# A change to a kernel

A Trainium2 kernel in raw Bass. Each change is traced through the code before it is run; then its result is given, and at the end why.

## The inputs

From the reference program:

~~~python
kernel_name = 'mk_prb_d2_jaxref_r8_d1d3a8'
~~~

The reference program's inputs, by name, type and shape:

~~~text
L0_attn_x: float32 [4, 1024, 128]
L0_attn_WQ: float32 [128, 128]
L0_attn_WK: float32 [128, 128]
L0_attn_WO: float32 [128, 128]
L0_attn_Winv: float32 [128, 128]
L0_attn_U_b: float32 [128, 64]
L0_attn_V_b: float32 [128, 64]
L0_attn_W_b: float32 [128, 64]
L0_attn_bias_b: float32 [128]
L0_attn_U_t: float32 [128, 64]
L0_attn_V_t: float32 [128, 64]
L0_attn_W_t: float32 [128, 64]
L0_attn_X_t: float32 [128, 64]
L0_attn_bias_t: float32 [128]
L0_attn_alpha_bi: float32 []
L0_attn_alpha_tri: float32 []
L0_ffn_W1: float32 [8, 128, 512]
L0_ffn_b1: float32 [8, 512]
L0_ffn_W2: float32 [8, 256, 128]
L0_ffn_b2: float32 [8, 128]
L0_ffn_Wr: float32 [128, 8]
L0_ffn_br: float32 [8]
L1_attn_c_attn_w: float32 [128, 384]
L1_attn_c_attn_b: float32 [384]
L1_attn_c_proj_w: float32 [128, 128]
L1_attn_c_proj_b: float32 [128]
L1_ffn_w_freq_real: float32 [128, 128]
L1_ffn_w_freq_imag: float32 [128, 128]
L1_ffn_bias: float32 [128]
~~~

## The kernel

This version passes the check below. Parts that the changes do not touch are left out, as marked.

~~~python
from contextlib import ExitStack
import numpy as np
import concourse.bass as bass
from concourse import mybir
F32 = mybir.dt.float32
F32R = mybir.dt.float32r
ALU = mybir.AluOpType
ACT = mybir.ActivationFunctionType
AX = mybir.AxisListType
B, T, D, R = 4, 1024, 128, 64
P = 128
NT = B * T // P
TB = T // P
C = 512
NC = B * T // C
E, HF = 8, 256
NH, HD = 16, 8
HG = 4
ST = 4
NS = T // ST
KW = NS + P
MASK = -10000.0
FAR = -1.0e38
EPS = 1e-5
KQ = 3 * HD
KM = KQ + 2
WEIGHTS = ["WQ", "WK", "WO", "Winv"]
THIN = ["U_b", "V_b", "W_b", "U_t", "V_t", "W_t", "X_t"]
class Chain:
    def __init__(self, eng, sem):
        self.eng, self.sem, self.n, self.turn, self.count = eng, sem, 0, None, 0
    def loop(self, turn, count):
        self.turn, self.count, self.at = turn, count, self.n
    def done(self, turns):
        assert self.n - self.at == self.count, (self.n - self.at, self.count)
        self.n, self.turn = self.at + turns * self.count, None
    def __call__(self, ins):
        self.n += 1
        ins.then_inc(self.sem, 1)
        self.eng.wait_ge(self.sem, self.n if self.turn is None else self.turn * self.count + self.n)
MISC = "XVKMYTUF"
MB = (2, 7)
N_LOADS = 32
PARTS = (2, 0, 1)
def layer1_steps():
    def turn(last):
        steps = []
        for g in range(HG):
            side = not (last and g == HG - 1)
            nb, ng = (g + 1) // HG, (g + 1) % HG
            done = 0
            for i in range(24):
                upto = min(32, max(0, (i - 3) * 2)) if side else 0
                more = [("A", nb, ng, j) for j in range(done, upto)]
                done = upto
                steps.append(("S", 0, g, i))
                steps += more
                if i >= 7 and i % 4 == 3:
                    steps += [("P", 0, g, j) for j in range(i - 7, i - 3)]
                if i == 15:
                    steps.append(("O", 0, g, 0))
                if i == 18:
                    steps.append(("T", 0, g, 0))
                if g and i == 4:
                    steps.append(("T", 0, g - 1, 1))
                if side and i < 4:
                    steps.append(("K", nb, ng, i))
                if side and i == 21:
                    steps += [("N", nb, ng, 0), ("M", nb, ng, 0)]
                if g == HG - 2 and i in (8, 11):
                    steps.append(("Y", 0, 0, int(i > 8)))
                if g == HG - 2 and not last and i in (14, 17):
                    steps.append(("X", 1, 0, int(i > 14)))
                if g == HG - 1 and i in (19, 22):
                    steps.append(("UF"[i > 19], 0, 0, 0))
            steps += [("P", 0, g, j) for j in range(20, 24)] + [("O", 0, g, 1)]
        tail = [("T", 0, HG - 1, 1), ("U", 0, 0, 1), ("F", 0, 0, 1)]
        if not last:
            v = [("V", 1, 0, js) for js in ((0, 3), (3, 6), (6, 8), (8, 10))]
            return steps + v[:2] + tail[:1] + v[2:3] + tail[1:2] + v[3:] + tail[2:]
        return steps + tail
    first = [("X", 0, 0, 0), ("X", 0, 0, 1)] + [("V", 0, 0, js) for js in ((0, 4), (4, 8), (8, 10))]
    first += [("K", 0, 0, i) for i in range(4)] + [("A", 0, 0, i) for i in range(32)]
    return first + [("N", 0, 0, 0), ("M", 0, 0, 0)], turn(False), turn(True)
class Walk:
    def __init__(self):
        self.before, self.per = dict.fromkeys(KINDS, 0), dict.fromkeys(KINDS, 0)
        self.turn = 0
        self.batch = 0
    def no(self, kind):
        return self.turn * self.per[kind] + self.before[kind]
    def misc(self):
        return sum(self.before[k] for k in MISC) % 2
    def misc_no(self):
        return self.turn * sum(self.per[k] for k in MISC) + sum(self.before[k] for k in MISC)
    def misc_fills(self):
        return self.turn * (sum(self.per[k] for k in MISC) // 2) + sum(self.before[k] for k in MISC) // 2
    def take(self, steps, do):
        for step in steps:
            do(self, *step)
            self.before[step[0]] += 1
    def run(self, eng, do):
        first, turn, last = layer1_steps()
        self.take(first, do)
        start, per = dict(self.before), {k: sum(s[0] == k for s in turn) for k in KINDS}
        assert sum(start[k] for k in MISC) % 2 == 0 and sum(per[k] for k in MISC) % 2 == 0
        with eng.Fori(0, B - 1) as b:
            self.turn, self.batch, self.per = b, b, per
            self.take(turn, do)
        self.turn, self.batch = 0, B - 1
        self.before = {k: start[k] + (B - 1) * per[k] for k in KINDS}
        self.take(last, do)
KINDS = "XVKANMSPOTUYF"
def build(nc, a, out):
    x_d = a["L0_attn_x"].rearrange("b (t p) d -> p (b t) d", p=P)
    out_d = out.rearrange("b (t p) d -> b p t d", p=P)
    with ExitStack() as ctx:
        def sb(name, shape, dt=F32, scope=ctx):
            return scope.enter_context(nc.sbuf_tensor(name, shape, dt))
        def sem(name):
            return ctx.enter_context(nc.semaphore(name))
        bank = [ctx.enter_context(nc.psum_tensor(f"bank{i}", [P, C], F32)) for i in range(8)]
# ... lines 123 to 131 left out
        MEAN, RSTD = 0, 1
# ... lines 133 to 137 left out
        G = sb("G", [P, D])
# ... lines 139 to 141 left out
        b2a = sb("b2a", [E + 1, D])
        Wr = sb("Wr", [P, E])
        brb = sb("brb", [P, E])
        gs = sb("gs", [P, 4, NT])
        desc = sb("desc", [P, E])
        w9 = sb("w9", [P, NT, E + 1])
        w9T = routing_a[0:E + 1, :]
        cw = sb("cw", [P, 3 * D])
        cb = sb("cb", [1, 3 * D])
        wrep = sb("wrep", [P, 2, NH, 32])
        brep = sb("brep", [1, 2, NH, 32])
        bqk = sb("bqk", [P, 2, HG])
        lowm = sb("lowm", [P, 2])
        bvb = sb("bvb", [P, D])
        cproj = sb("cproj", [P, D])
        bias2 = sb("bias2", [2, D])
        mask1 = routing_a[:, 0:TB * KW].rearrange("p (t k) -> p t k", t=TB)
        mstr = sb("mstr", [P, C])
        mloc = sb("mloc", [P, P])
        mstr_r = sb("mstr_r", [P, C], F32R)
        mloc_r = sb("mloc_r", [P, P], F32R)
        maskc = sb("maskc", [P, 2])
        NV = (2 + TB) * NH * (HD + 1)
        vaug = tokens_a[:, 0:NV].rearrange("p (j h e) -> p j h e", h=NH, e=HD + 1)
        qz = sb("qz", [P, 2, 4, T], F32R)
        junk = routing_a[:, TB * KW:(TB + 2) * KW].rearrange("p (t k) -> p t k", t=2)
        rd = sb("rd", [P, 2, 16])
        mx = sb("mx", [P, 2, 4, TB])
        nm = sb("nm", [P, 4, 2, TB])
        nmr = sb("nmr", [P, 4, TB], F32R)
        mT = sb("mT", [TB * 8, P], F32R)
        pT = tokens_a[:, NV:NV + 8 * C].rearrange("p (u q) -> p u q", u=8)
        onum = tokens_a[:, NV + 8 * C:NV + 10 * C].rearrange("p (u q) -> p u q", u=2)
        on = weights_a[:, 0:TB * D].rearrange("p (t d) -> p t d", t=TB)
        oT = weights_a[:, TB * D:TB * D + T].rearrange("p (u q) -> p u q", u=2)
        yo = weights_a[:, 2 * T:2 * T + 2 * C].rearrange("p (u t d) -> p u t d", u=2, t=4)
        layer0 = ExitStack()
        rcount = sb("rcount", [P, T], scope=layer0)
        w = {n: sb("w_" + n, [P, D], scope=layer0) for n in WEIGHTS}
        vb_t = sb("rq", [P, 3 * R], scope=layer0)
        wb_t = sb("rk", [P, 3 * R], scope=layer0)
        ub2 = sb("ub2", [P, 2 * R], scope=layer0)
        ut = sb("ut", [P, R], scope=layer0)
        LQ = sb("LQ", [P, 3 * R], scope=layer0)
        LK = sb("LK", [P, 4 * R], scope=layer0)
        UB = sb("UB", [P, D], scope=layer0)
        UT = sb("UT", [R, D], scope=layer0)
# ... lines 189 to 204 left out
        xn2T = sb("xn2T", [P, T])
        kt = sb("kt", [P, 2, C])
        hp = sb("hp", [P, 2, C], F32R)
        qs = sb("qs", [P, T], F32R)
        ks = sb("ks", [P, 2, T], F32R)
# ... lines 210 to 223 left out
        w9c_ready = sem("w9c_ready")
        m_ps, m_used = sem("m_ps"), [sem("m_used0"), sem("m_used1")]
        kt_ready, hp_ready, qk_ready = sem("kt_ready"), sem("hp_ready"), sem("qk_ready")
        a_ps, a_used = sem("a_ps"), sem("a_used")
        q_rows, qz_clear = sem("q_rows"), sem("qz_clear")
        n_part, n_ready, m_rows = sem("n_part"), sem("n_ready"), sem("m_rows")
        s_ps, p_ready, p_used = sem("s_ps"), sem("p_ready"), sem("p_used")
        on_ready, rd_ready, o_clear = sem("on_ready"), sem("rd_ready"), sem("o_clear")
# ... lines 232 to 234 left out
        def misc_full(eng, w):
            eng.wait_ge(m_ps, w.misc_no() + 1)
        def misc_read(eng, w):
            eng.wait_ge(m_used[w.misc()], w.misc_fills() + 2)
        @block.sync
        def _(sp):
            for b in range(B):
                sp.dma_start(x[:, b * TB:(b + 1) * TB, :], x_d[:, b * TB:(b + 1) * TB, :]).then_inc(x_in[b], 16)
            sp.dma_start(W1[:, :, :], a["L0_ffn_W1"].rearrange("e d h -> d e h")).then_inc(w1_in, 16)
            for k in range(2):
                sp.dma_start(W2[:, :, k, :], a["L0_ffn_W2"][:, k * P:(k + 1) * P, :].rearrange("e p d -> p e d")).then_inc(w1_in, 16)
            sp.dma_start(b1[:, :, :], a["L0_ffn_b1"]).then_inc(w1_in, 16)
            def layer1(w, kind, ahead, g, i):
                if kind == "K" and i == 1:
                    sp.wait_ge(qk_ready, w.no("K") + 3)
                    for r in range(4):
                        rows = slice(32 * r, 32 * r + 32)
                        sp.dma_start(qz[rows, g % 2, r, :].bitcast(F32), qs[rows, :].bitcast(F32)).then_inc(q_rows, 16)
                elif kind == "M":
                    misc_read(sp, w)
                    for r in range(4):
                        for s in range(2):
                            row = r * 2 * TB + s * TB
                            sp.dma_start(qz[32 * r + KQ + s:32 * r + KQ + s + 1, g % 2, r, :].bitcast(F32),
                                         mT[row:row + TB, :].bitcast(F32)).then_inc(m_rows, 16)
                elif kind == "F":
                    misc_read(sp, w)
                    sp.dma_start(out_d[bass.ds(w.batch, 1), :, 4 * i:4 * i + 4, :].rearrange("a p t d -> (a p) t d"),
                                 yo[:, i, :, :]).then_inc(out_done[i], 16)
            sp.wait_ge(qz_clear, 1)
            Walk().run(sp, layer1)
            for k in range(2):
                sp.wait_ge(out_done[k], 16 * (B + 1))
        @block.scalar
        def _(act):
            act.sem_inc(r_act, 2)
            act.sem_inc(xT_used, 2)
# ... lines 272 to 276 left out
            loads += [(vb_t[:, 0:R], a["L0_attn_V_b"]), (vb_t[:, 2 * R:3 * R], a["L0_attn_V_t"]),
# ... lines 278 to 289 left out
                      (bvb[:, :], a["L1_attn_c_attn_b"][2 * D:3 * D].partition_broadcast(P)),
                      (lowm[:, :], a["low_rows"]), (rcount[:, :], a["rcount"].partition_broadcast(P)),
                      (desc[:, :], a["desc"].partition_broadcast(P)), (ident[:, :], a["ident"]),
                      (cproj[:, :], a["L1_attn_c_proj_w"]),
# ... lines 294 to 296 left out
            for dst, src in loads:
                act.dma_start(dst, src).then_inc(w_in, 16)
            def root(n):
                act.wait_ge(var_ready, n)
                nc.scalar.activation(ln[:, 2, :], ln[:, 1, :], ACT.Sqrt).then_inc(sq_ready, 1)
            def xT_out(dst, turn, g):
                act.wait_ge(xT_done, turn * 2 + g + 3)
                nc.scalar.activation(dst, bank[g][:, :], ACT.Copy).then_inc(xT_used, 1)
            root(1)
            with act.Fori(0, NC // 2) as i:
# ... lines 307 to 319 left out
            with act.Fori(0, NC) as c:
# ... lines 321 to 326 left out
                for e in range(E):
                    for j in range(2):
                        u = 2 * e + j
                        act.wait_ge(h_ps, c * 2 * E + u + 1)
                        act.wait_ge(h_used, c * 2 * E + u + 1)
                        nc.scalar.activation(sil[:, u % 2, :], bank[2 * (u % 2)][:, :], ACT.Silu,
                                             bias=b1[:, j, e:e + 1]).then_inc(sil_ready, 1)
            root(2)
            def layer1(w, kind, ahead, g, i):
                if kind in "XU":
                    misc_full(act, w)
                    dst = xn2T[:, i * C:(i + 1) * C] if kind == "X" else oT[:, i, :]
                    nc.scalar.activation(dst, bank[MB[w.misc()]][:, :], ACT.Copy).then_inc(m_used[w.misc()], 1)
                elif kind == "K":
                    misc_full(act, w)
                    act.wait_ge(qk_ready, w.no("K") + 1)
                    nc.scalar.activation(kt[:, w.before["K"] % 2, :], bank[MB[w.misc()]][:, :], ACT.Identity,
                                         bias=bqk[:, i // 2, g:g + 1]).then_inc(m_used[w.misc()], 1)
                elif kind == "M":
                    misc_full(act, w)
                    act.wait_ge(m_rows, w.no("M") * 128 + 128)
                    nc.scalar.activation(mT[:, :], bank[MB[w.misc()]][0:8 * TB, 0:P],
                                         ACT.Copy).then_inc(m_used[w.misc()], 1)
                elif kind == "S":
                    u = w.before["S"]
                    act.wait_ge(s_ps, w.no("S") + 1)
                    act.wait_ge(p_used, w.no("S") + 1)
                    later = (PARTS[i % 12 // 4], i // 12) == (1, 0)
                    nc.scalar.activation(pT[:, u % 8, :], bank[3 + u % 3][:, :], ACT.Exp,
                                         bias=maskc[:, 0:1] if later else 0.0).then_inc(p_ready, 1)
                elif kind == "O":
                    act.wait_ge(p_used, w.no("P") + 8)
                    nc.scalar.activation(onum[:, i, :], bank[6][:, :], ACT.Copy).then_inc(on_ready, 1)
            Walk().run(act, layer1)
        @block.gpsimd
        def _(pool):
            pool.sem_inc(yw_used, 2)
            pool.sem_inc(qk_ready, 2)
            pool.sem_inc(m_rows, 128)
            pool.sem_inc(q_rows, 64)
            link = Chain(pool, g_chain)
            nc.gpsimd.memset(ones[:, :], 1.0)
            nc.gpsimd.memset(qz[:, :, :, :].bitcast(F32), 0.0).then_inc(qz_clear, 1)
            nc.gpsimd.memset(maskc[:, :], MASK)
            nc.gpsimd.memset(w9[:, :, 0:1], 1.0)
            nc.gpsimd.memset(mstr[:, :], 0.0)
            link(nc.gpsimd.memset(mloc[:, :], 0.0))
            nc.gpsimd.memset(wrep[:, :, :, :], 0.0)
            nc.gpsimd.memset(brep[:, :, :, :], 0.0)
            nc.gpsimd.affine_select(out=mstr[:, :], in_=mstr[:, :], compare_op=ALU.is_ge, fill=MASK,
                                    base=-(ST - 1), pattern=[[1, C]], channel_multiplier=-ST)
            link(nc.gpsimd.affine_select(out=mloc[:, :], in_=mloc[:, :], compare_op=ALU.is_ge, fill=MASK,
                                         base=0, pattern=[[1, P]], channel_multiplier=-1))
            for lo, other in ((0, 64), (64, 0)):
                last = nc.gpsimd.memset(mloc[lo:lo + 64, other:other + 64], FAR)
            link(last)
            link(nc.gpsimd.memset(brep[:, 1, :, KQ:KM], 1.0))
            pool.sem_inc(g_const, 1)
            pool.wait_ge(w_in, 16 * N_LOADS)
            scale = float(np.float32(1) / np.sqrt(np.float32(HD)))
            for src, dst in ((cw, wrep), (cb, brep)):
                for s in range(3):
                    for k in range(2):
                        last = nc.gpsimd.tensor_scalar(dst[:, k, :, s * HD:(s + 1) * HD],
                                                       src[:, k * D:(k + 1) * D].rearrange("p (h e) -> p h e", h=NH),
                                                       scale if k == 0 else 1.0, None, ALU.mult)
            last.then_inc(g_const, 1)
            for b in range(B):
                pool.wait_ge(z_sum, b + 1)
                nc.gpsimd.tensor_tensor(z[:, b * T:(b + 1) * T], z[:, b * T:(b + 1) * T], rcount[:, :],
                                        ALU.mult).then_inc(z_ready, 1)
            pool.wait_ge(w9T_ready, NC)
            with pool.Fori(0, NC) as c:
                pool.wait_ge(r_dve, c * 4 + 4)
                nc.gpsimd.tensor_copy(w9c[:, :], w9T[:, bass.ds(c * C, C)]).then_inc(w9c_ready, 1)
                pool.wait_ge(r_dve, c * 4 + 8)
                for e in range(E):
                    pool.wait_ge(y_used, c * E + e + 3)
                    pool.wait_ge(yw_used, c * E + e + 2)
                    pool.sem_inc(apart, 1)
                    xs = x[:, bass.ds(c * 4, 4), :]
                    nc.gpsimd.tensor_tensor(xs, xs, yw[:, e % 2, :, :], ALU.add).then_inc(yw_used, 1)
            nc.gpsimd.memset(vaug[:, :, :, HD:HD + 1], 1.0)
            link(nc.gpsimd.memset(mask1, 0.0))
            nc.gpsimd.affine_select(out=mask1[:, :, 0:NS], in_=mask1[:, :, 0:NS], compare_op=ALU.is_ge, fill=MASK,
                                    base=-(ST - 1), pattern=[[P, TB], [-ST, NS]], channel_multiplier=1)
            last = nc.gpsimd.affine_select(out=mask1[:, :, NS:KW], in_=mask1[:, :, NS:KW], compare_op=ALU.is_ge, fill=MASK,
                                           base=0, pattern=[[0, TB], [-1, P]], channel_multiplier=1)
            link(last)
            for lo, other in ((0, 64), (64, 0)):
                last = nc.gpsimd.memset(mask1[lo:lo + 64, :, NS + other:NS + other + 64], FAR)
            last.then_inc(g_const, 1)
            def layer1(w, kind, ahead, g, i):
                if kind == "K":
                    k, n = i // 2, w.before["K"] % 2
                    misc_read(pool, w)
                    pool.sem_inc(apart, 1)
                    nc.gpsimd.tensor_scalar(hp[:, n, :], kt[:, n, :], lowm[:, k:k + 1], None,
                                            ALU.mult).then_inc(hp_ready, 1)
                    pool.wait_ge(hp_ready, w.no("K") + 1)
                    dst = ks[:, g % 2, :] if k else qs
                    if i == 0:
                        pool.wait_ge(q_rows, w.no("M") * 64 + 64)
                        pool.sem_inc(apart, 1)
                    nc.gpsimd.tensor_tensor(dst[:, (i % 2) * C:(i % 2 + 1) * C], kt[:, n, :],
                                            hp[:, n, :].bitcast(F32), ALU.subtract).then_inc(qk_ready, 1)
            Walk().run(pool, layer1)
        @block.vector
        def _(dve):
            dve.sem_inc(r_dve, 4)
            dve.sem_inc(h_used, 2)
            dve.sem_inc(y_used, 2)
            dve.sem_inc(a_used, 2)
            dve.sem_inc(m_used[0], 1)
            dve.sem_inc(m_used[1], 1)
            link = Chain(dve, d_chain)
            V = nc.vector
            def layer_norm(turn):
                even, odd = stats[:, :, 1], stats[:, :, 4]
                mean, var, sd, s0, s1, rstd = (ln[:, k, :] for k in (0, 1, 2, 3, 4, 5))
                V.tensor_tensor(s0, even, odd, ALU.add)
                V.tensor_tensor(s1, even, odd, ALU.subtract)
                link(V.tensor_tensor(var, stats[:, :, 2], stats[:, :, 5], ALU.add))
                V.tensor_scalar(mean, s0, 0.5, None, ALU.mult)
                V.tensor_scalar(var, var, 1.0 / D, EPS, ALU.mult, ALU.add)
                link(V.tensor_tensor(s1, s1, s1, ALU.mult))
                V.scalar_tensor_tensor(out=var, in0=s1, scalar=0.25, in1=var, op0=ALU.mult, op1=ALU.add).then_inc(var_ready, 1)
                dve.wait_ge(sq_ready, turn)
                link(V.reciprocal(rstd, sd))
                link(V.tensor_tensor(s0, rstd, rstd, ALU.mult))
# ... lines 457 to 459 left out
            def normalise(tile, g):
                for t in range(4):
                    last = V.tensor_scalar(xst[:, g, t, :], x[:, tile(4 * g + t), :].rearrange("p a d -> p (a d)"),
                                           ln[:, 0, tile(4 * g + t)], ln[:, 5, tile(4 * g + t)],
                                           ALU.subtract, ALU.mult)
                last.then_inc(xn_ready, 1)
            for b in range(B):
                dve.wait_ge(x_in[b], 16)
                with dve.Fori(0, TB) as t:
                    V.bn_stats(stats[:, bass.ds(t + b * TB, 1), :].rearrange("p a s -> p (a s)"),
                               x[:, bass.ds(t + b * TB, 1), :].rearrange("p a d -> p (a d)"))
            link(V.memset(al[:, 2:3], 1.0))
            layer_norm(1)
# ... lines 473 to 479 left out
            V.tensor_copy(woT[:, :], bank[2][:, 2 * R:2 * R + D])
            V.tensor_scalar(aT[:, :, :], bank[3][:, 0:2 * D].rearrange("p (k n) -> p k n", k=2), 1.0 / D, None, ALU.mult)
            V.tensor_copy(al[R:2 * R, 2:3], al[R:2 * R, 0:1])
            link(V.scalar_tensor_tensor(out=bb[:, 2:3], in0=bb[:, 0:1], scalar=al[:, 0:1], in1=bb[:, 0:1],
# ... lines 484 to 486 left out
            dve.wait_ge(g_const, 1)
            dve.wait_ge(xT_used, NC + 2)
            for b in range(B):
                V.tensor_tensor_scan(z[:, b * T:(b + 1) * T], ones[:, :], xnT[:, b * T:(b + 1) * T], 0.0,
                                     ALU.mult, ALU.add).then_inc(z_sum, 1)
            dve.wait_ge(set2, 1)
            V.tensor_copy(LQ[:, :], bank[4][:, 0:3 * R])
            V.tensor_copy(LK[:, 0:3 * R], bank[4][:, 3 * R:6 * R])
            V.tensor_copy(G[:, :], bank[4][:, 6 * R:8 * R])
            V.tensor_scalar(UB[:, :], bank[5][:, 0:D], al[:, 2:3], None, ALU.mult)
            V.tensor_scalar(UT[:, :], bank[5][0:R, D:2 * D], al[0:R, 1:2], None, ALU.mult)
            V.tensor_copy(b2a[0:1, :], bank[5][0:1, 2 * D:3 * D])
            V.tensor_copy(bqk[:, :, :], bank[5][:, 3 * D:3 * D + 8].rearrange("p (k g) -> p k g", k=2)).then_inc(set2_sb, 1)
            dve.wait_ge(lg_ps, 1)
            wide = [P, NT, E]
            link(V.tensor_tensor(lg[:, :, :], bank[0][:, 0:NT * E].rearrange("p (t e) -> p t e", t=NT),
                                 brb[:, :].unsqueeze(1).broadcast_to(wide), ALU.add))
            def top(logits, hot, best, tmp):
                link(V.tensor_reduce(best, logits, AX.X, ALU.max))
                link(V.tensor_tensor(hot, logits, best.unsqueeze(2).broadcast_to(wide), ALU.is_equal))
                link(V.tensor_tensor(hot, hot, desc[:, :].unsqueeze(1).broadcast_to(wide), ALU.mult))
                link(V.tensor_reduce(tmp, hot, AX.X, ALU.max))
                link(V.tensor_tensor(hot, hot, tmp.unsqueeze(2).broadcast_to(wide), ALU.is_equal))
            top(lg[:, :, :], gt[:, 0, :, :], gs[:, 0, :], gs[:, 3, :])
            link(V.scalar_tensor_tensor(out=gt[:, 1, :, :], in0=gt[:, 0, :, :], scalar=-3.0e38, in1=lg[:, :, :],
# ... lines 512 to 514 left out
            dve.wait_ge(exp_ready, 1)
            link(V.tensor_scalar(gs[:, 0, :], gs[:, 3, :], 1.0, None, ALU.add))
            link(V.reciprocal(gs[:, 1, :], gs[:, 0, :]))
            link(V.tensor_tensor(gs[:, 2, :], gs[:, 3, :], gs[:, 1, :], ALU.mult))
# ... lines 519 to 521 left out
            with dve.Fori(0, NC) as c:
                xs = x[:, bass.ds(c * 4, 4), :]
                def weigh(e):
                    dve.wait_ge(y_ps, c * E + e + 1)
                    dve.wait_ge(yw_used, c * E + e + 1)
                    V.tensor_tensor(yw[:, e % 2, :, :], bank[4 + e % 2][:, :].rearrange("p (t d) -> p t d", t=4),
                                    w9[:, bass.ds(c * 4, 4), e + 1:e + 2].broadcast_to([P, 4, D]),
                                    ALU.mult).then_inc(y_used, 1)
# ... lines 530 to 537 left out
                for e in range(E):
# ... lines 539 to 544 left out
                    if e == 0:
                        dve.wait_ge(r_ps, c * 5 + 5)
                        V.tensor_tensor(xs, xs, bank[7][:, :].rearrange("p (t d) -> p t d", t=4),
                                        ALU.add).then_inc(r_dve, 1)
                    else:
                        weigh(e - 1)
                weigh(E - 1)
# ... lines 552 to 560 left out
            def layer1(w, kind, ahead, g, i):
                if kind == "X":
                    normalise(lambda t: bass.ds((w.batch + ahead) * TB + t, 1), i)
                    return
                if kind in "VTYF":
                    misc_full(dve, w)
                if kind in MISC:
                    misc, used = bank[MB[w.misc()]], m_used[w.misc()]
                if kind == "V":
                    lo, hi = i
                    V.tensor_tensor(vaug[:, lo:hi, :, 0:HD],
                                    misc[:, 0:(hi - lo) * D].rearrange("p (j h e) -> p j h e", h=NH, e=HD),
                                    bvb[:, :].rearrange("p (h e) -> p h e", h=NH).unsqueeze(1)
                                    .broadcast_to([P, hi - lo, NH, HD]), ALU.add).then_inc(used, 1)
                elif kind == "A":
                    u = w.before["A"]
                    t, r = divmod(i, 4)
                    dve.wait_ge(a_ps, w.no("A") + 1)
                    dve.sem_inc(apart, 1)
                    V.tensor_tensor_reduce(junk[:, u % 2, :], bank[u % 2][:, 0:KW], mask1[:, t, :], 1.0, -3.0e38,
                                           ALU.add, ALU.max, mx[:, g % 2, r, t:t + 1]).then_inc(a_used, 1)
                elif kind == "N":
                    dve.wait_ge(a_used, w.no("A") + 2)
                    V.tensor_scalar(nmr[:, :, :], mx[:, g % 2, :, :], -1.0, None, ALU.mult).then_inc(n_part, 1)
                    dve.wait_ge(n_part, w.no("N") + 1)
                    V.tensor_copy(nm[:, :, 0, :], nmr[:, :, :].bitcast(F32))
                    V.scalar_tensor_tensor(out=nm[:, :, 1, :], in0=mx[:, g % 2, :, :], scalar=-1.0,
                                           in1=nmr[:, :, :].bitcast(F32), op0=ALU.mult,
                                           op1=ALU.subtract).then_inc(n_ready, 1)
                elif kind == "T":
                    sums = misc[:, :].rearrange("p (t r e) -> p t r e", t=4, r=4)
                    inv = rd[:, i, :].rearrange("p (t r e) -> p t r e", t=4, e=1)
                    V.reciprocal(inv, sums[:, :, :, HD:HD + 1]).then_inc(rd_ready, 1)
                    dve.wait_ge(rd_ready, w.no("T") + 1)
                    V.tensor_tensor(on[:, 4 * i:4 * i + 4, g * 32:(g + 1) * 32].rearrange("p t (r e) -> p t r e", r=4),
                                    sums[:, :, :, 0:HD], inv.broadcast_to([P, 4, 4, HD]), ALU.mult).then_inc(used, 1)
                elif kind == "Y":
                    xs = x[:, bass.ds(w.batch * TB + 4 * i, 4), :]
                    V.tensor_tensor(xs, xs, misc[:, :].rearrange("p (t d) -> p t d", t=4), ALU.add).then_inc(used, 1)
                    y_done[i] = (used, w.misc_fills() + 2)
                elif kind == "F":
                    dve.wait_ge(*y_done[i])
                    dve.wait_ge(out_done[i], w.batch * 16 + 16)
                    V.tensor_tensor(yo[:, i, :, :], x[:, bass.ds(w.batch * TB + 4 * i, 4), :],
                                    misc[:, :].rearrange("p (t d) -> p t d", t=4), ALU.add).then_inc(used, 1)
            Walk().run(dve, layer1)
        @block.tensor
        def _(pe):
            pe.sem_inc(xT_done, 2)
            pe.sem_inc(p_used, 8)
            def transposes(turn, g):
                pe.wait_ge(xn_ready, turn * 2 + g + 1)
                pe.wait_ge(xT_used, turn * 2 + g + 1)
                for t in range(4):
                    last = pe.transpose(bank[g][:, t * P:(t + 1) * P], xst[:, g, t, :], ident[:, :])
                last.then_inc(xT_done, 1)
            def mm(o, l, r_, first=True, last=True, **k):
                return pe.matmul(o, l, r_, start=first, stop=last, **k)
            pe.wait_ge(w_in, 16 * N_LOADS)
            cos, sin, nsin = (dft[:, k, :] for k in range(3))
# ... lines 621 to 661 left out
                def hidden(e):
                    for j in range(2):
                        u = 2 * e + j
                        pe.wait_ge(h_used, c * 2 * E + u + 1)
                        for half in range(2):
                            last = mm(bank[2 * (u % 2) + half][:, :], W1[:, e, half * HF + j * P:half * HF + (j + 1) * P], xc)
                        last.then_inc(h_ps, 1)
                def down(e):
                    pe.wait_ge(h_used, c * 2 * E + 2 * e + 4)
                    pe.wait_ge(y_used, c * E + e + 1)
                    for t in range(4):
                        for j in range(2):
                            last = mm(bank[4 + e % 2][:, t * P:(t + 1) * P], actT[:, e % 2, j, t * P:(t + 1) * P],
                                      W2[:, e, j, :], j == 0, j == 1)
                    last.then_inc(y_ps, 1)
# ... lines 677 to 704 left out
            def layer1(w, kind, ahead, g, i):
                tiles = [slice(k * P, (k + 1) * P) for k in range(4)]
                if kind in MISC:
                    pe.wait_ge(m_used[w.misc()], w.misc_fills() + 1)
                    o = bank[MB[w.misc()]]
                if kind in "VKF":
                    for bank_of, fills in pending:
                        if bank_of != w.misc():
                            pe.wait_ge(m_used[bank_of], fills)
                    pending.clear()
                if kind == "X":
                    pe.wait_ge(xn_ready, w.no("X") + NC + 1)
                    for k in range(4):
                        last = pe.transpose(o[:, tiles[k]], xst[:, i, k, :], ident[:, :])
                    last.then_inc(m_ps, 1)
                    pending.append((w.misc(), w.misc_fills() + 2))
                elif kind == "V":
                    for k, j in enumerate(range(*i)):
                        rows = xn2T[:, ST - 1 + C * j:C * (j + 1):ST] if j < 2 else xn2T[:, (j - 2) * P:(j - 1) * P]
                        last = mm(o[:, tiles[k]], rows, cw[:, 2 * D:3 * D])
                    last.then_inc(m_ps, 1)
                elif kind == "K":
                    mm(o[:, :], wrep[:, i // 2, 4 * g:4 * g + 4, :].rearrange("p h e -> p (h e)"),
                       xn2T[:, (i % 2) * C:(i % 2 + 1) * C]).then_inc(m_ps, 1)
                elif kind == "A":
                    u = w.before["A"]
                    t, r = divmod(i, 4)
                    if i == 0:
                        pe.wait_ge(qk_ready, w.no("K") + 2)
                        pe.wait_ge(q_rows, w.no("M") * 64 + 128)
                    pe.wait_ge(a_used, w.no("A") + 1)
                    q = qz[:, g % 2, r, t * P:(t + 1) * P]
                    mm(bank[u % 2][:, 0:NS], q, ks[:, g % 2, ST - 1:T:ST])
                    mm(bank[u % 2][:, NS:KW], q, ks[:, g % 2, t * P:(t + 1) * P]).then_inc(a_ps, 1)
                elif kind == "M":
                    pe.wait_ge(n_ready, w.no("N"))
                    pe.sem_inc(apart, 1)
                    pe.transpose(o[0:8 * TB, 0:P], nm[:, :, :, :].rearrange("p r s t -> p (r s t)"),
                                 ident[:, :]).then_inc(m_ps, 1)
                elif kind == "S":
                    u = w.before["S"]
                    qc, r, part = i // 12, i % 4, PARTS[i % 12 // 4]
                    if i == 0:
                        pe.wait_ge(m_rows, w.no("M") * 128 + 128)
                    pe.wait_ge(p_ready, w.no("S") + 1)
                    o = bank[3 + u % 3]
                    q = qz[:, g % 2, r, qc * C:(qc + 1) * C]
                    if part < 2:
                        keys = ks[:, g % 2, ST - 1 + C * part:C * (part + 1):ST]
                        last = mm(o[:, :], keys, q, True, part != qc)
                        if part == qc:
                            last = mm(o[:, :], identr[:, :], mstr_r[:, :], False, True)
                    else:
                        for j, s in enumerate(tiles):
                            mm(o[:, s], ks[:, g % 2, qc * C + j * P:qc * C + (j + 1) * P], q[:, s],
                               j == 0, False, skip_group_check=True)
                        last = mm(o[:, :].rearrange("p (t k) -> p t k", t=4), identr[:, :],
# ... lines 762 to 764 left out
                elif kind == "P":
                    u = w.before["P"]
                    qc, r, part = i // 12, i % 4, PARTS[i % 12 // 4]
                    pe.wait_ge(p_ready, w.no("P") + 4)
                    if i % 12 == 0:
                        pe.wait_ge(on_ready, w.no("O") + 1)
                    o = bank[6][32 * r:32 * r + HD + 1, :]
                    if part < 2:
                        last = mm(o, vaug[:, part, 4 * g + r, :], pT[:, u % 8, :], False, part == 1,
                                  skip_group_check=True)
                    else:
                        for j, s in enumerate(tiles):
                            last = mm(o[:, s], vaug[:, 2 + 4 * qc + j, 4 * g + r, :], pT[:, u % 8, s],
                                      j == 0, False, skip_group_check=True)
                    last.then_inc(p_used, 1)
                elif kind == "T":
                    pe.wait_ge(on_ready, w.no("O") + 1)
                    for s in tiles:
                        last = pe.transpose(o[:, s], onum[:, i, s], ident[:, :])
                    last.then_inc(m_ps, 1)
                    attended[i] = (w.misc(), w.misc_fills() + 2)
                elif kind == "U":
                    bank_of, fills = attended[i]
                    if bank_of != w.misc():
                        pe.wait_ge(m_used[bank_of], fills)
                    for k, s in enumerate(tiles):
                        last = pe.transpose(o[:, s], on[:, 4 * i + k, :], ident[:, :])
# ... lines 792 to 804 left out
INS = """L0_attn_x L0_attn_WQ L0_attn_WK L0_attn_WO L0_attn_Winv L0_attn_U_b L0_attn_V_b L0_attn_W_b L0_attn_bias_b
# ... lines 806 to 808 left out
def constants():
    k = np.arange(D)
    angle = 2.0 * np.pi * ((k[:, None] * k[None, :]) % D) / D
    low = np.zeros((P, 2))
    low[:, 0] = k % 32 // HD == 2
    low[:, 1] = k % 32 // HD == 1
    made = {"dft": np.stack([np.cos(angle), np.sin(angle), -np.sin(angle)], 1), "low_rows": low,
            "rcount": 1.0 / np.arange(1, T + 1), "desc": np.arange(E, 0, -1), "ident": np.eye(P)}
    return {n: np.ascontiguousarray(v, np.float32) for n, v in made.items()}
def kernel(**inputs):
# ... lines 819 to 829 left out
    for name, v in arrays.items():
        args[name[:-5]] = nc.dram_tensor(name, v.shape, mybir.dt.from_np(v.dtype), kind="ExternalInput").ap()
    out = nc.dram_tensor("out_dram", (B, T, D), F32, kind="ExternalOutput").ap()
# ... lines 833 to 836 left out
~~~

## The check

Each version is built for the chip and then run in the instruction-level simulator with its race detector on. The run must end, and the outputs must be finite and agree with the reference within bounds. A version can fail by a data race, a semaphore race, a deadlock, NaN or inf, wrong values, a read of memory that it has not written, or a refusal by the build. The simulator fills memory that was never written with NaN and refuses most reads of bytes that still belong to an earlier tile.

## Change 1, to the kernel above

~~~diff
--- before.py
+++ after.py
@@ -44,28 +44,35 @@
 PARTS = (2, 0, 1)
 def layer1_steps():
     def turn(last):
-        steps = []
+        steps, n_a = [], 24
         for g in range(HG):
             side = not (last and g == HG - 1)
             nb, ng = (g + 1) // HG, (g + 1) % HG
-            done = 0
             for i in range(24):
-                upto = min(32, max(0, (i - 3) * 2)) if side else 0
-                more = [("A", nb, ng, j) for j in range(done, upto)]
-                done = upto
+                more = []
+                while n_a < 32 and (n_a - 24) * 3 < (i + 1) * 4:
+                    more.append(("A", 0, g, n_a))
+                    n_a += 1
+                if i == 6 and side:
+                    n_a = 0
+                while i >= 6 and side and n_a < 24 and n_a * 3 < (i - 5) * 4:
+                    more.append(("A", nb, ng, n_a))
+                    n_a += 1
                 steps.append(("S", 0, g, i))
                 steps += more
                 if i >= 7 and i % 4 == 3:
                     steps += [("P", 0, g, j) for j in range(i - 7, i - 3)]
                 if i == 15:
                     steps.append(("O", 0, g, 0))
-                if i == 18:
+                if i == 20:
                     steps.append(("T", 0, g, 0))
                 if g and i == 4:
                     steps.append(("T", 0, g - 1, 1))
                 if side and i < 4:
                     steps.append(("K", nb, ng, i))
-                if side and i == 21:
+                if i == 6:
+                    steps += [("N", 0, g, 1), ("M", 0, g, 1)]
+                if side and i == 18:
                     steps += [("N", nb, ng, 0), ("M", nb, ng, 0)]
                 if g == HG - 2 and i in (8, 11):
                     steps.append(("Y", 0, 0, int(i > 8)))
@@ -80,15 +87,16 @@
             return steps + v[:2] + tail[:1] + v[2:3] + tail[1:2] + v[3:] + tail[2:]
         return steps + tail
     first = [("X", 0, 0, 0), ("X", 0, 0, 1)] + [("V", 0, 0, js) for js in ((0, 4), (4, 8), (8, 10))]
-    first += [("K", 0, 0, i) for i in range(4)] + [("A", 0, 0, i) for i in range(32)]
+    first += [("K", 0, 0, i) for i in range(4)] + [("A", 0, 0, i) for i in range(24)]
     return first + [("N", 0, 0, 0), ("M", 0, 0, 0)], turn(False), turn(True)
 class Walk:
     def __init__(self):
         self.before, self.per = dict.fromkeys(KINDS, 0), dict.fromkeys(KINDS, 0)
         self.turn = 0
         self.batch = 0
-    def no(self, kind):
-        return self.turn * self.per[kind] + self.before[kind]
+    def no(self, kind, of=1):
+        assert self.per[kind] % of == 0 and self.before[kind] % of == 0
+        return self.turn * (self.per[kind] // of) + self.before[kind] // of
     def misc(self):
         return sum(self.before[k] for k in MISC) % 2
     def misc_no(self):
@@ -151,6 +159,7 @@
         wrep = sb("wrep", [P, 2, NH, 32])
         brep = sb("brep", [1, 2, NH, 32])
         bqk = sb("bqk", [P, 2, HG])
+        bqk_low = sb("bqk_low", [P, 2, HG])
         lowm = sb("lowm", [P, 2])
         bvb = sb("bvb", [P, D])
         cproj = sb("cproj", [P, D])
@@ -167,9 +176,9 @@
         junk = routing_a[:, TB * KW:(TB + 2) * KW].rearrange("p (t k) -> p t k", t=2)
         rd = sb("rd", [P, 2, 16])
         mx = sb("mx", [P, 2, 4, TB])
-        nm = sb("nm", [P, 4, 2, TB])
-        nmr = sb("nmr", [P, 4, TB], F32R)
-        mT = sb("mT", [TB * 8, P], F32R)
+        nm = sb("nm", [P, 2, 4, 2, TB // 2])
+        nmr = sb("nmr", [P, 4, TB // 2], F32R)
+        mT = sb("mT", [4 * TB, 2, P], F32R)
         pT = tokens_a[:, NV:NV + 8 * C].rearrange("p (u q) -> p u q", u=8)
         onum = tokens_a[:, NV + 8 * C:NV + 10 * C].rearrange("p (u q) -> p u q", u=2)
         on = weights_a[:, 0:TB * D].rearrange("p (t d) -> p t d", t=TB)
@@ -254,9 +263,9 @@
                     misc_read(sp, w)
                     for r in range(4):
                         for s in range(2):
-                            row = r * 2 * TB + s * TB
-                            sp.dma_start(qz[32 * r + KQ + s:32 * r + KQ + s + 1, g % 2, r, :].bitcast(F32),
-                                         mT[row:row + TB, :].bitcast(F32)).then_inc(m_rows, 16)
+                            row = (r * 2 + s) * TB // 2
+                            sp.dma_start(qz[32 * r + KQ + s:32 * r + KQ + s + 1, g % 2, r, i * C:(i + 1) * C].bitcast(F32),
+                                         mT[row:row + TB // 2, i, :].bitcast(F32)).then_inc(m_rows, 16)
                 elif kind == "F":
                     misc_read(sp, w)
                     sp.dma_start(out_d[bass.ds(w.batch, 1), :, 4 * i:4 * i + 4, :].rearrange("a p t d -> (a p) t d"),
@@ -340,12 +349,15 @@
                 elif kind == "K":
                     misc_full(act, w)
                     act.wait_ge(qk_ready, w.no("K") + 1)
-                    nc.scalar.activation(kt[:, w.before["K"] % 2, :], bank[MB[w.misc()]][:, :], ACT.Identity,
-                                         bias=bqk[:, i // 2, g:g + 1]).then_inc(m_used[w.misc()], 1)
+                    n, k = w.before["K"] % 2, i // 2
+                    nc.scalar.activation(hp[:, n, :], bank[MB[w.misc()]][:, :], ACT.Identity,
+                                         bias=bqk_low[:, k, g:g + 1], scale=lowm[:, k:k + 1]).then_inc(hp_ready, 1)
+                    nc.scalar.activation(kt[:, n, :], bank[MB[w.misc()]][:, :], ACT.Identity,
+                                         bias=bqk[:, k, g:g + 1]).then_inc(m_used[w.misc()], 1)
                 elif kind == "M":
                     misc_full(act, w)
                     act.wait_ge(m_rows, w.no("M") * 128 + 128)
-                    nc.scalar.activation(mT[:, :], bank[MB[w.misc()]][0:8 * TB, 0:P],
+                    nc.scalar.activation(mT[:, i, :], bank[MB[w.misc()]][0:4 * TB, 0:P],
                                          ACT.Copy).then_inc(m_used[w.misc()], 1)
                 elif kind == "S":
                     u = w.before["S"]
@@ -420,13 +432,10 @@
                 if kind == "K":
                     k, n = i // 2, w.before["K"] % 2
                     misc_read(pool, w)
+                    dst = ks[:, g % 2, :] if k else qs
                     pool.sem_inc(apart, 1)
-                    nc.gpsimd.tensor_scalar(hp[:, n, :], kt[:, n, :], lowm[:, k:k + 1], None,
-                                            ALU.mult).then_inc(hp_ready, 1)
-                    pool.wait_ge(hp_ready, w.no("K") + 1)
-                    dst = ks[:, g % 2, :] if k else qs
                     if i == 0:
-                        pool.wait_ge(q_rows, w.no("M") * 64 + 64)
+                        pool.wait_ge(q_rows, w.no("K", 4) * 64 + 64)
                         pool.sem_inc(apart, 1)
                     nc.gpsimd.tensor_tensor(dst[:, (i % 2) * C:(i % 2 + 1) * C], kt[:, n, :],
                                             hp[:, n, :].bitcast(F32), ALU.subtract).then_inc(qk_ready, 1)
@@ -496,6 +505,9 @@
             V.tensor_scalar(UB[:, :], bank[5][:, 0:D], al[:, 2:3], None, ALU.mult)
             V.tensor_scalar(UT[:, :], bank[5][0:R, D:2 * D], al[0:R, 1:2], None, ALU.mult)
             V.tensor_copy(b2a[0:1, :], bank[5][0:1, 2 * D:3 * D])
+            for k in range(2):
+                V.tensor_scalar(bqk_low[:, k, :], bank[5][:, 3 * D + k * HG:3 * D + (k + 1) * HG], lowm[:, k:k + 1],
+                                None, ALU.mult)
             V.tensor_copy(bqk[:, :, :], bank[5][:, 3 * D:3 * D + 8].rearrange("p (k g) -> p k g", k=2)).then_inc(set2_sb, 1)
             dve.wait_ge(lg_ps, 1)
             wide = [P, NT, E]
@@ -580,11 +592,12 @@
                     V.tensor_tensor_reduce(junk[:, u % 2, :], bank[u % 2][:, 0:KW], mask1[:, t, :], 1.0, -3.0e38,
                                            ALU.add, ALU.max, mx[:, g % 2, r, t:t + 1]).then_inc(a_used, 1)
                 elif kind == "N":
+                    top4 = mx[:, g % 2, :, 4 * i:4 * i + 4]
                     dve.wait_ge(a_used, w.no("A") + 2)
-                    V.tensor_scalar(nmr[:, :, :], mx[:, g % 2, :, :], -1.0, None, ALU.mult).then_inc(n_part, 1)
+                    V.tensor_scalar(nmr[:, :, :], top4, -1.0, None, ALU.mult).then_inc(n_part, 1)
                     dve.wait_ge(n_part, w.no("N") + 1)
-                    V.tensor_copy(nm[:, :, 0, :], nmr[:, :, :].bitcast(F32))
-                    V.scalar_tensor_tensor(out=nm[:, :, 1, :], in0=mx[:, g % 2, :, :], scalar=-1.0,
+                    V.tensor_copy(nm[:, i, :, 0, :], nmr[:, :, :].bitcast(F32))
+                    V.scalar_tensor_tensor(out=nm[:, i, :, 1, :], in0=top4, scalar=-1.0,
                                            in1=nmr[:, :, :].bitcast(F32), op0=ALU.mult,
                                            op1=ALU.subtract).then_inc(n_ready, 1)
                 elif kind == "T":
@@ -731,7 +744,7 @@
                     t, r = divmod(i, 4)
                     if i == 0:
                         pe.wait_ge(qk_ready, w.no("K") + 2)
-                        pe.wait_ge(q_rows, w.no("M") * 64 + 128)
+                        pe.wait_ge(q_rows, w.no("K", 4) * 64 + 64)
                     pe.wait_ge(a_used, w.no("A") + 1)
                     q = qz[:, g % 2, r, t * P:(t + 1) * P]
                     mm(bank[u % 2][:, 0:NS], q, ks[:, g % 2, ST - 1:T:ST])
@@ -739,12 +752,12 @@
                 elif kind == "M":
                     pe.wait_ge(n_ready, w.no("N"))
                     pe.sem_inc(apart, 1)
-                    pe.transpose(o[0:8 * TB, 0:P], nm[:, :, :, :].rearrange("p r s t -> p (r s t)"),
+                    pe.transpose(o[0:4 * TB, 0:P], nm[:, i, :, :, :].rearrange("p r s t -> p (r s t)"),
                                  ident[:, :]).then_inc(m_ps, 1)
                 elif kind == "S":
                     u = w.before["S"]
                     qc, r, part = i // 12, i % 4, PARTS[i % 12 // 4]
-                    if i == 0:
+                    if i % 12 == 0:
                         pe.wait_ge(m_rows, w.no("M") * 128 + 128)
                     pe.wait_ge(p_ready, w.no("S") + 1)
                     o = bank[3 + u % 3]
~~~

### Trace

1. Hunks in order.
   - `layer1_steps`: A 0-23 of the next group run from i=6, and A 24-31 run in i=0..5 of their own group. T(.,0) moves from i=18 to i=20. N/M are split into halves, at i=6 (half 1) and i=18 (half 0 of the next group). `first` keeps 24 A steps.
   - `Walk.no` gets a divisor `of`.
   - New `bqk_low`; `nm`, `nmr` and `mT` are reshaped by halves.
   - SP "M": DMAs write `qz` columns `i*C:(i+1)*C`.
   - ACT "K": makes `hp` as well as `kt`. ACT "M": writes `mT[:, i, :]`.
   - Pool "K": loses the `hp` op and its `hp_ready` wait; the `q_rows` wait goes by K.
   - DVE: writes `bqk_low`; N works on `top4`.
   - PE: A's `q_rows` wait, M's transpose of `nm[:, i]`, and S's `m_rows` wait at i%12==0.

2. A schedule. For i=0..5, `(n_a - 24) * 3 < (i + 1) * 4` gives 24,25 / 26 / 27 / 28,29 / 30 / 31, so n_a=32 before i=6. From i=6 the limit is n_a*3 < (i-5)*4: two at i=6, 16 issued by i=17 (n*3<48), and 24 by i=23 (n*3<72). N half 0 at i=18 needs t=0..3, which is j=0..15. These are issued, and `a_used >= no("A") + 2` covers all of them. With side false, n_a stays at 32. Per turn A is 128 and the start is 24, both even, so `u % 2` slots stay right.

3. Could M half 0 spoil the scores of A 24-31? The A scores need zero rows KQ and KQ+1. The K DMA copies all 32 rows of `qs`, whose two rows are zero for q. M half 0 writes columns 0:512 only. A 16-31 read t=4..7, columns 512:1024. M half 1 at i=6 follows A 31 through N's `a_used` wait. The columns are disjoint, so this closes.

4. `q_rows` counts. The initial value is 64, and each group adds 4*16=64. At the first A(0), K=4, so the wait is 1*64+64=128, as before. The next group's A(0) at i=6 has K=8, wait 192. Pool K(0): K=0 gives 64, K=4 gives 128. The assertion in `no` holds, because K ends at i=3 and A(0) is at i=6. Per turn K=16 divides by 4.

5. `m_rows`. Initial 128, and each M adds 8*16=128. S(0,0) comes after one M: 256. S(0,12) comes after M half 1: 384. S(1,0) comes after three Ms: 512. Each wait is the full total issued so far, and ACT's M wait keeps a later M from issuing DMAs before the earlier ones land. No partial count can satisfy them.

6. MISC parity. The start is X2+V3+K4+M1=10, and M goes from 4 to 8 per turn, so the parity is unchanged. M's operand is 4*2*4=32 columns, so the output is `o[0:32, 0:P]`, matching `mT` with 32 rows. DMA rows `(r*2+s)*8//2` are 0,4,..,28, each taking 4 rows of 128 = 512 elements. `nm[:, i]` is rewritten only after N's `a_used` wait, which depends on A matmuls queued after the earlier transpose; the Trainium skill's TensorE page states that MATMULs start and complete in program order.

7. `hp`: who writes it, and is Pool ordered behind that write? ACT writes `hp[:, n, :]`, then `kt` with the `m_used` increment, and Pool waits through `misc_read`. ACT is strict FIFO, and its last activation in the pair carries the increment. The overwrite of slot n waits for `qk_ready >= no("K") + 1`: with initial 2, K=2 waits for 3, meaning K0's subtract is done. `lowm` as a per-partition scale is a legal [P,1] operand. `bqk_low` is written by DVE after `set2`, with PE past its `w_in` wait, and before the `bqk` write that carries `set2_sb`. Closed, subject to the lines left out of the set2 code.

8. T moved to i=20: who consumes its output? T(g,0) writes `on[:, 0:4, g*32:(g+1)*32]`. The consumer is U: `pe.transpose(o[:, s], on[:, 4 * i + k, :], ident[:, :])`, reading all 128 columns. U(0) is placed by the unchanged line `if g == HG - 1 and i in (19, 22): steps.append(("UF"[i > 19], 0, 0, 0))`, so at g=3, i=19. Before the change T(3,0) sat at i=18, ahead of it. Now the order for g=3 is U(0) at 19, T(3,0) at 20, F(0) at 22.

9. Does any wait rescue it? U does `bank_of, fills = attended[i]`. At i=19 `attended[0]` was last set by T(2,0) at g=2, i=20, so a wait on it would be for group 2's normalisation. Every engine walks the same list, so DVE writes columns 96:128 of `on` only after U's fill. U(0) therefore transposes columns 96:128 from older content: in batch 0 whatever the shared `weights_a` held, in batches 1-3 the previous batch's heads 12-15.

10. Does this show first as a race? PE issues U before T(3,0). DVE's write in T(3,0) follows `misc_full` for a transpose queued behind U, so the overwrite is ordered after U's read. In later batches, the previous T(3,0) write was ordered by its `m_used` being consumed before its misc bank was refilled. In batch 0 the bytes hold earlier contents of `weights_a`. Its allocation is left out, so whether every byte there was written is not seen; `on` starts at its beginning and layer 0 used the array, and batches 1-3 read finite data in any case.

11. Effect. `oT[:, 0, :]` has rows 96:128 wrong for tokens 0..511 of each batch. F(0) at i=22 projects them with the stale heads. U(1) stands in the tail after T(3,1), so it is right. A quarter of the attention heads is wrong in half the tokens.

12. Deadlock? U's wait refers to an earlier fill that completes; S(12) waits for M at i=6, which is earlier in the list. None is seen. Space grows by roughly half a KiB per partition; no total can be formed.

13. Weighing. The half-split maxima, counts and `hp` rewrite all close. The certain fault is U(0) ahead of T(3,0), met on every schedule in every batch, ordered and most likely finite. The forecast is wrong values, with NaN from unwritten `weights_a` bytes a small alternative.

Verdict before the run: it gives wrong values (chance of passing: 3 in 100).

### Result

The version failed with a data race.

~~~text
RaceCondition: Single-core race (core 0)
READ(qz) without proper synchronization with prior op WRITE(qz) that updates m_rows to 272, but this READ only waited on m_rows >= 256. The prior op is SDMA packets on HWDGE queue of SP (qSPDynamicHW) engines 0,1,2,3 (#24 on engine 0).
Prior Instruction I-94 :  SP DMACopy wait:S[m_used0]>=R[SP_tmp_91] out=[dt.float32@qz_set+197120:[[8192, 1], [128, 4], [1, 128]]] in=[dt.float32@mT_set+128:[[256, 4], [1, 1], [1, 128]]] queue=qSPDynamicHW mode=Copy oob_is_err=True cce_op=AluOpType.bypass single_packet=False ant_dge_precooked=False  update:S[m_rows]+=16
Current Instruction I-4760 :  PE Matmult wait:S[a_used]>=R[PE_tmp_4757] out=[dt.float32@bank0_set:[[512, 128], [1, 256]]] in=[dt.float32r@ks_set+3:[[2048, 128], [4, 256]], dt.float32r@qz_set+512:[[8192, 128], [1, 128]]] start_tensor_calc=True stop_tensor_calc=True tile_size=(128, 128) tile_position=(0, 0) 
~~~

## Trying a fix

I-4760 reads `qz_set+512`: `A` step 16 (t=4, r=0) of an even group. I-94 is the first `m_rows` DMA of the second `M`, group 0's half 1 (256+16=272), writing row 24 from column 512. After i=6 sets `n_a` to 0 and issues two steps, n_a=2 re-enters the first loop at i=7: (2-24)*3 < 32, so `A(0, g, 2)` to 31 run for the old group. PE has then waited only for `S(0,0)`'s 256. The next group loses steps 2 to 23; trace step 2 missed this. The line at fault is that loop's unguarded condition. A repair must confine it to i<6; a wait would leave the next group's maxima missing. Step 8's separate ordering fault also needs `U(0)` after `T(3,0)`.

~~~diff
--- before.py
+++ after.py
@@ -51,5 +51,5 @@
             for i in range(24):
                 more = []
-                while n_a < 32 and (n_a - 24) * 3 < (i + 1) * 4:
+                while i < 6 and n_a < 32 and (n_a - 24) * 3 < (i + 1) * 4:
                     more.append(("A", 0, g, n_a))
                     n_a += 1
@@ -79,6 +79,6 @@
                 if g == HG - 2 and not last and i in (14, 17):
                     steps.append(("X", 1, 0, int(i > 14)))
-                if g == HG - 1 and i in (19, 22):
-                    steps.append(("UF"[i > 19], 0, 0, 0))
+                if g == HG - 1 and i in (21, 22):
+                    steps.append(("UF"[i > 21], 0, 0, 0))
             steps += [("P", 0, g, j) for j in range(20, 24)] + [("O", 0, g, 1)]
         tail = [("T", 0, HG - 1, 1), ("U", 0, 0, 1), ("F", 0, 0, 1)]
~~~

The guard ends the own-group loop at 31 and leaves `n_a` at 24 after each group with a successor, so every group gets 32 steps once and `M` half 1 follows its readers. `U(0)` at i=21 follows `T(3,0)` at 20 and precedes `F(0)`. Counts of `A` and MISC per turn stay 128 and 44. Remaining risk: `U` and `F` become adjacent outside the last turn, relying on `pending` entries partly in left-out lines; the tail already has that adjacency. Chance of passing: 85 in 100.

The patched version passed the check.

The run confirms that the version with both hunks passes the check, in the simulator and not on a chip. The `i < 6` guard cures the race; no wait is added. The `U(0)` hunk was not tested alone, so step 8's fault rests on the printed schedule. It gives up only an earlier place for `U(0)`. Two wordings are off. "The next group loses steps 2 to 23": except in the last turn's group 3, they come late, at that group's own i=7. "stay 128": the failing turn had 136.

## Why change 1 failed

By the Trainium skill's DMA page, only the full completion increment means that the data has landed. PE's last wait on `m_rows` covers `M` half 0 and none of half 1's DMAs, and the wait that covers them stands at S(0,12), behind the repeated `A` reads.

Before the change, all 32 `A` steps of a group came ahead of its single `M`, and N's `a_used` wait put the row writes after those reads. A chip can be harmed too. The read can meet half-written rows, and at its first N the next group has only two of its 24 early maxima, so that N reads entries of `mx` not yet computed for it.

The second fault, by the printed schedule, breaks another rule: a step that reads `on` has to stand after every step that writes those columns for its batch. Waits that follow the wrong order make it race-free, so it would show as stale values or, if bytes of `weights_a` were never written, which left-out lines decide, as NaN in batch 0. T at i=18 ahead of U at i=19 protected it before.

The trace in hindsight. Step 2 failed. It ran the first loop only for i=0..5 and the second from i=6, and never evaluated the first loop's condition at i=7. It assumed that `n_a` climbs to 24 for the next group. The first bullet of step 1 makes the same error: from i=6 only A 0 and A 1 of the next group are emitted.

The real count is 8+2+30 = 40 A steps in group 0 and 2+30 = 32 in each later group of a non-last turn, 136 in all, not 128. N half 0 at i=18 therefore lacks A 2 to 15 of its group.

Step 3's ordering claim falls with this, since A 16 to 31 of group 0 are emitted again after M half 1. Its disjoint columns fail too: A 2 to 15, emitted at i=7, read columns 0:512 after M half 0 of their own group, so rows KQ and KQ+1 are no longer zero there. Step 5 checked the waits of S but not the A steps placed between M and S(0,12). Step 13's claim that the half-split closes is false, and so is its forecast that wrong values would show first.

The fault in steps 8 and 9 is real by the printed schedule.

To carry over. When a schedule generator reuses one counter for two loops and resets it midway, evaluate both conditions on every trip after the reset and list the emitted steps. Then check that the semaphore waits order each emitted read with the writes to the same bytes.
